# A change to a kernel

A Trainium2 kernel in Tile for eight cores. Each change is traced through the code before it is run; then its result is given, and at the end why.

## The inputs

From the reference program:

~~~python
kernel_name = 'mk_adj_preln_d2_adj_128_641b36'
def setup_float32(seed: int = 0):
    np.random.seed(seed)
    _w = jnp.asarray
    def _rec_inputs():
        import jax
        import jax.numpy as jnp
        _gk = jax.random.key(0)
        x = -0.003407 + 1.001 * jax.random.normal(jax.random.fold_in(_gk, 1), (3327, 128), jnp.float32)
        _a = jax.random.bernoulli(jax.random.fold_in(_gk, 2), 0.00961827, (3327, 3327))
        _a = jnp.logical_or(_a, jnp.swapaxes(_a, -1, -2))
        _a = jnp.logical_or(_a, jnp.eye(3327, dtype=bool))
        _af = _a.astype(jnp.float32)
        _af = _af * jax.random.uniform(jax.random.fold_in(_gk, 3), (3327, 3327), jnp.float32, 0.05, 1)
        adj = _af
        return x, adj
    x, adj = _rec_inputs()
    def _L0_gnn_setup():
        import jax, jax.numpy as jnp
        import numpy as np
        N = 1024
        IN_DIM = 128
        OUT_DIM = 128
        HEADS = 4
        def _gatv2_head(x, A_shape, w1, w2, a, Wlin):
            x1 = x @ w1
            x2 = x @ w2
            E = jax.nn.leaky_relu(x1[:, None, :] + x2[None, :, :], negative_slope=0.01)
            s = E @ a
            s = jnp.tanh(s / 8.0) * 8.0
            s = jnp.exp(s) * A_shape
            s = s / jnp.sum(s, axis=-1, keepdims=True)
            out = s @ x @ Wlin.T
            return jax.nn.leaky_relu(out, negative_slope=0.01)
        key = jax.random.key(0)
        ks = jax.random.split(key, 7)
        x = jax.random.normal(ks[0], (N, IN_DIM), dtype=jnp.float32)
        A_shape = jax.random.uniform(ks[1], (N, N), dtype=jnp.float32)
        w1 = jax.random.normal(ks[2], (HEADS, IN_DIM, OUT_DIM), dtype=jnp.float32)
        w2 = jax.random.normal(ks[3], (HEADS, IN_DIM, OUT_DIM), dtype=jnp.float32)
        a = jax.random.normal(ks[4], (HEADS, OUT_DIM), dtype=jnp.float32)
        Wlin = jax.random.normal(ks[5], (HEADS, OUT_DIM, IN_DIM), dtype=jnp.float32) * (1.0 / np.sqrt(IN_DIM))
        w = jax.random.normal(ks[6], (OUT_DIM * HEADS, OUT_DIM), dtype=jnp.float32)
        return {'x': x, 'A_shape': A_shape, 'w1': w1, 'w2': w2, 'a': a, 'Wlin': Wlin, 'w': w}
    _L0_gnn_all = _L0_gnn_setup()
    _L0_gnn_in = {k: v for k, v in _L0_gnn_all.items() if k in ('w1', 'w2', 'a', 'Wlin', 'w', )}
    del _L0_gnn_all
    def _L1_gnn_setup():
        import jax, jax.numpy as jnp
        import numpy as np
        N = 8192
        IN_DIM = 128
        OUT_DIM = 128
        EDGE_P = 0.002
        key = jax.random.key(0)
        k1, k2, k3, k4 = jax.random.split(key, 4)
        H = jax.random.normal(k1, (N, IN_DIM), dtype=jnp.float32)
        A = (jax.random.uniform(k2, (N, N)) < EDGE_P).astype(jnp.float32)
        limit = np.sqrt(6.0 / (IN_DIM + OUT_DIM)).astype(np.float32)
        W = jax.random.uniform(k3, (OUT_DIM, IN_DIM), minval=-limit, maxval=limit, dtype=jnp.float32)
        bound = 1.0 / np.sqrt(IN_DIM)
        b = jax.random.uniform(k4, (OUT_DIM,), minval=-bound, maxval=bound, dtype=jnp.float32)
        return {'H': H, 'A': A, 'W': W, 'b': b}
    _L1_gnn_all = _L1_gnn_setup()
    _L1_gnn_in = {k: v for k, v in _L1_gnn_all.items() if k in ('W', 'b', )}
    del _L1_gnn_all
    return {
        "x": x,
        "adj": adj,
        "L0_gnn_w1": _L0_gnn_in["w1"],
        "L0_gnn_w2": _L0_gnn_in["w2"],
        "L0_gnn_a": _L0_gnn_in["a"],
        "L0_gnn_Wlin": _L0_gnn_in["Wlin"],
        "L0_gnn_w": _L0_gnn_in["w"],
        "L1_gnn_W": _L1_gnn_in["W"],
        "L1_gnn_b": _L1_gnn_in["b"],
    }
def setup_inputs():
    return {k: jnp.asarray(v).astype(jnp.bfloat16) for k, v in setup_float32(0).items()}
~~~

## The kernel

This version passes the check below. Lines that stand in the diff are not repeated here, as marked.

~~~python
import numpy as np
import ml_dtypes
import concourse.bass as bass
from concourse import mybir
# ... lines 5 to 10 stand in the diff
N = 3327
D = 128
H = 4
C = 104
NB = 32
R = 416
RT = 4
# ... lines 18 to 23 stand in the diff
    ap = ap.unsqueeze(axis)
    shape = list(ap.shape)
    shape[axis] = n
    return ap.broadcast_to(shape)
def kernel(tc, ins, outs):
    nc = tc.nc
    x, adj = ins["x"], ins["adj"]
    out = outs[0]
# ... lines 32 to 146 stand in the diff
            nc.vector.tensor_copy(x1T[:, h, :], ps[:, 0:R])
            for q in range(8):
                ps = PP.tile([128, 512], F32, name="pfx")
                nc.tensor.matmul(ps[:, 0:R], w2[:, h, :], hT[:, q * R:(q + 1) * R], start=True, stop=True)
                nc.vector.tensor_copy(x2T[:, h, q * R:(q + 1) * R], ps[:, 0:R])
        with tc.For_i(0, NP, 1) as ip:
            ST = P.tile([C, NB, 128], BF, name="STf")
            with tc.For_i(0, 32, 1) as r:
                sc = PP.tile([C, H, NB], F32, name="pfs")
                th = P.tile([C, H, NB], F32, name="thf")
                for h in range(H):
                    b1 = P.tile([128, 1], F32, name="b1f")
                    nc.vector.tensor_copy(b1[:], x1T[:, h, bass.ds(ip * 32 + r, 1)])
                    z = P.tile([128, NB * C], BF, name="zf", bufs=2)
                    nc.scalar.activation(z[:], x2T[:, h, :], AF.Identity, bias=b1[:])
                    nc.vector.scalar_tensor_tensor(z[:], z[:], ALPHA, z[:], OP.mult, OP.max)
                    for b in range(NB):
                        nc.tensor.matmul(sc[:, h, b:b + 1], z[:, b * C:(b + 1) * C], aT[:, h:h + 1], start=True, stop=True)
                nc.scalar.activation(th[:], sc[:], AF.Tanh, scale=0.125)
                nc.scalar.activation(th[:], th[:], AF.Exp, scale=8.0)
                col = nc.snap((r // 16) * 64 + r % 16)
                for h in range(H):
                    nc.vector.tensor_tensor(ST[:, :, bass.ds(col + 16 * h, 1)],
                                            th[:, h, :].unsqueeze(2), AT[:, :, bass.ds(ip * 32 + r, 1)], OP.mult)
            pn = PP.tile([128, 512], F32, name="pfx")
            for b in range(NB):
# ... lines 173 to 192 stand in the diff
            nc.tensor.matmul(ps[:], wlT[:, h, :], numT[:, h, :], start=True, stop=True)
            zl = P.tile([128, R], F32, name="zl", bufs=2)
            nc.scalar.mul(zl[:], ps[:], ALPHA)
            nc.vector.tensor_tensor(lh[:, h, :], ps[:], zl[:], OP.max)
        px = PP.tile([C, RT, D], F32, name="px")
        for t in range(RT):
            for h in range(H):
                nc.tensor.matmul(px[:, t, :], lh[:, h, t * C:(t + 1) * C], wo[:, h, :], start=(h == 0), stop=(h == H - 1))
        xn = P.tile([C, RT, D], F32, name="xn")
        nc.vector.tensor_tensor(xn[:], px[:], xo[:], OP.add)
        st = P.tile([C, RT, 6], F32, name="st2")
        mv = P.tile([C, RT, 2], F32, name="mv2")
        ve = P.tile([C, RT], F32, name="ve2")
        rs = P.tile([C, RT], F32, name="rs2")
        nm = P.tile([C, RT], F32, name="nm2")
        mh = P.tile([C, RT], F32, name="mh2")
        nc.vector.memset(mh[:], -0.5)
        for t in range(RT):
            nc.vector.bn_stats(st[:, t, :], xn[:, t, :])
            nc.vector.bn_aggr(mv[:, t, :], st[:, t, :])
        nc.vector.tensor_scalar(ve[:], mv[:, :, 1], EPS, None, OP.add)
        nc.gpsimd.tensor_tensor(rs[:], ve[:], mh[:], OP.pow)
        nc.vector.scalar_tensor_tensor(nm[:], mv[:, :, 0], -1.0, rs[:], OP.mult, OP.mult)
        h2 = P.tile([C, RT, D], BF, name="h2")
        for t in range(RT):
            nc.scalar.activation(h2[:, t, :], xn[:, t, :], AF.Relu, bias=nm[:, t:t + 1], scale=rs[:, t:t + 1])
        ps = PP.tile([128, R], BF, name="pt")
        for t in range(RT):
            nc.tensor.transpose(ps[:, t * C:(t + 1) * C], h2[:, t, :], ident[0:C, 0:C])
        h2T = P.tile([128, R], BF, name="h2T")
        nc.vector.tensor_copy(h2T[:], ps[:])
        zs = P.tile([128, RT * D], BF, name="zs")
        nc.vector.memset(zs[:], 0.0)
        ph = PP.tile([C, RT, D], F32, name="px")
        for t in range(RT):
            nc.tensor.matmul(ph[:, t, :], h2T[:, t * C:(t + 1) * C], wgT[:], start=True, stop=False)
            nc.tensor.matmul(ph[:, t, :], ones[0:1, 0:C], brow[:], start=False, stop=True)
        for t in range(RT):
            nc.vector.tensor_scalar(zs[0:C, t * D:(t + 1) * D], ph[:, t, :], dinv[:, t:t + 1], None, OP.mult)
        za = P.tile([128, 8, RT * D], BF, name="za")
        with tc.collective(replica_groups=[list(range(8))], shared_outs=[za[:]], sems=1) as cc:
# ... lines 234 to 244 stand in the diff
        nc.vector.tensor_tensor(y[:], py[:], zs[0:C, :].rearrange("p (t d) -> p t d", t=RT), OP.add)
        for t in range(RT):
            nc.scalar.activation(y[:, t, :], y[:, t, :], AF.Relu, scale=dinv[:, t:t + 1])
        nc.vector.tensor_tensor(yo[0:C, :].rearrange("p (t d) -> p t d", t=RT), y[:], xn[:], OP.add)
        ya = P.tile([128, 8, RT * D], BF, name="ya")
        with tc.collective(replica_groups=[list(range(8))], shared_outs=[ya[:]], sems=1) as cc:
            (recv,) = cc.sems
            cc.remote_dma_broadcast_einops(ya[:], yo[:], remote_sem=recv, repeat="R p f -> S p R f")
            cc.wait_inc(recv, 16, acquire=[ya[:]])
        yv = ya[0:C].rearrange("p r (t d) -> p (r t) d", d=D)
        nc.sync.dma_start(out=out[0:3 * C, :].rearrange("(b p) d -> p b d", p=C), in_=yv[:, 0:3, :])
        nc.scalar.dma_start(out=out[3 * C:R - 1, :], in_=yv[0:C - 1, 3, :])
        nc.sync.dma_start(out=out[R - 1:N, :].rearrange("(b p) d -> p b d", p=C), in_=yv[:, 4:NB, :])
~~~

## The check

Each version is built for the chip and then run in the instruction-level simulator with its race detector on. The run must end, and the outputs must be finite and agree with the reference within bounds. A version can fail by a data race, a semaphore race, a deadlock, NaN or inf, wrong values, a read of memory that it has not written, or a refusal by the build. The simulator fills memory that was never written with NaN and refuses most reads of bytes that still belong to an earlier tile. Tile gives a tile its slot at its first write; tiles of one tag take their slots in the order in which the code first writes them, while other ready work may be reordered; a deadlock over slots is found when the kernel is built.

## Change 1, to the kernel above

~~~diff
--- before.py
+++ after.py
@@ -5,6 +5,7 @@
 dt = mybir.dt
 OP = mybir.AluOpType
 AF = mybir.ActivationFunctionType
+E = mybir.EngineType
 BF = dt.bfloat16
 F32 = dt.float32
 PSUM = bass.MemoryType.PSUM
@@ -18,6 +19,11 @@
 NP = 13
 EPS = 1e-5
 ALPHA = 0.01
+SEG = 13
+NSEG = 8
+CAP = 64
+NF = 56
+WX = H * D
 def input_shard_spec():
     return {}
 def bc(ap, axis, n):
@@ -32,115 +38,554 @@
     pid = nc.partition_id()
     start = nc.snap(pid * R - ((pid + 7) // 8), min_val=0, max_val=N - R)
     ident_d = nc.inline_tensor(np.eye(128).astype(ml_dtypes.bfloat16), name="ident_c")
+    wt = np.zeros((C, 248), np.float32)
+    for p in range(C):
+        wt[p, 120 + p // SEG] = 2.0 ** (p % SEG)
+    wt_d = nc.inline_tensor(wt.astype(ml_dtypes.bfloat16), name="wt_c")
+    mkd = nc.dram_tensor("mkd", [NB * NSEG, R], F32)
+    x1d = nc.dram_tensor("x1d", [R, WX], BF)
+    p1d = nc.dram_tensor("p1d", [R, NB * H], BF)
+    ljd = nc.dram_tensor("ljd", [NP, NB, 2, CAP], BF)
+    lid = nc.dram_tensor("lid", [NP, NB, 2, CAP], BF)
     with tc.tile_pool(name="keep", bufs=1) as K:
         ident = K.tile([128, 128], BF, name="ident")
-        nc.sync.dma_start(out=ident[:], in_=ident_d[:, :])
         AT = K.tile([C, NB, R], BF, name="AT")
         h1 = K.tile([C, NB, D + 2], BF, name="h1")
-        hT = K.tile([128, NB * C], BF, name="hT")
         hTo = K.tile([128, R], BF, name="hTo")
         xo = K.tile([C, RT, D], BF, name="xo")
         w1 = K.tile([128, H, D], BF, name="w1")
         w2 = K.tile([128, H, D], BF, name="w2")
         aT = K.tile([128, H], BF, name="aT")
+        a2 = K.tile([128, H, 2], BF, name="a2")
         wlT = K.tile([128, H, D], BF, name="wlT")
         wo = K.tile([128, H, D], BF, name="wo")
         wgT = K.tile([128, D], BF, name="wgT")
         brow = K.tile([1, D], BF, name="brow")
         ones = K.tile([128, 128], BF, name="ones")
+        onef = K.tile([128, 1], F32, name="onef")
         dinv = K.tile([C, RT], F32, name="dinv")
-        numN = K.tile([128, NP, D], BF, name="numN")
-        nc.vector.memset(ones[:], 1.0)
-        nc.vector.memset(h1[:, :, D:D + 2], 1.0)
-        with tc.tile_pool(name="pro", bufs=1) as P, tc.tile_pool(name="prop", bufs=2, space=PSUM) as PP:
-            xs = P.tile([C, NB + RT, D], BF, name="xs")
-            nc.sync.dma_start(out=xs[:, 0:4, :], in_=x[0:R, :].rearrange("(b p) d -> p b d", p=C))
-            nc.sync.dma_start(out=xs[:, 4:NB, :], in_=x[R - 1:N, :].rearrange("(b p) d -> p b d", p=C))
-            nc.sync.dma_start(out=xs[:, NB:, :], in_=x[bass.ds(start, R), :].rearrange("(b p) d -> p b d", p=C))
-            nc.scalar.dma_start(out=w2[:], in_=ins["L0_gnn_w2"][:, :, :].rearrange("h d f -> d h f"))
-            nc.scalar.dma_start(out=w1[:], in_=ins["L0_gnn_w1"][:, :, :].rearrange("h d f -> d h f"))
-            nc.scalar.dma_start(out=wo[:], in_=ins["L0_gnn_w"][:, :].rearrange("(h o) f -> o h f", o=D))
-            nc.scalar.dma_start(out=brow[:], in_=ins["L1_gnn_b"][:].unsqueeze(0))
-            wln = P.tile([128, H + 1, D], BF, name="wln")
-            nc.scalar.dma_start(out=wln[:, 0:H, :], in_=ins["L0_gnn_Wlin"][:, :, :].rearrange("h o d -> o h d"))
-            nc.scalar.dma_start(out=wln[:, H, :], in_=ins["L1_gnn_W"][:, :])
-            an = P.tile([H, D], BF, name="an")
-            nc.scalar.dma_start(out=an[:], in_=ins["L0_gnn_a"][:, :])
-            An = P.tile([C, RT, NB * C], BF, name="An")
-            nc.vector.memset(An[:, :, R:R + 1], 0.0)
+        nnz = K.tile([1, 1], F32, name="nnz")
+        flag = K.tile([1, 1], dt.int32, name="flag")
+        cnt = K.tile([128, 2 * 4], F32, name="cnt")
+        prow = K.tile([128, 1], F32, name="prow")
+        idk = K.tile([128, 128], F32, name="idk")
+        numT = K.tile([128, H, R], BF, name="numT")
+        with tc.tile_pool(name="xsp", bufs=1) as X, tc.tile_pool(name="lst", bufs=1) as Z:
+            XS = [[X.tile([128, 8, WX], BF, name=f"xs{v}{g}") for g in range(4)] for v in range(2)]
+            nc.vector.memset(cnt[:], 0.0)
+            PL = [X.tile([128, 2, NB, H], BF, name=f"pl{v}") for v in range(2)]
+            with tc.manual_schedule(engines={E.PE, E.Activation, E.DVE, E.Pool, E.SP}):
+                ed = Edges(tc, Z, locals())
+                with (tc.tile_pool(name="pro", bufs=1) as P,
+                      tc.tile_pool(name="prop", bufs=2, space=PSUM) as PP):
+                    prologue(tc, ins, start, P, PP, ed, locals())
+                edge_scores(tc, ed, locals())
+        fl = nc.values_load(flag[0:1, 0:1], min_val=0, max_val=1)
+        with tc.If(fl != 0):
+            dense_scores(tc, ident, AT, h1, hTo, w1, w2, aT, numT)
+        layer_tail(tc, out, ident, AT, ones, xo, wlT, wo, wgT, brow, dinv, numT)
+def prologue(tc, ins, start, P, PP, ed, v):
+    nc = tc.nc
+    x, adj = ins["x"], ins["adj"]
+    (ident, AT, h1, hTo, xo, w1, w2, aT, a2, wlT, wo, wgT, brow, ones, onef, dinv, nnz, prow, idk, XS, PL) = [
+        v[k] for k in "ident AT h1 hTo xo w1 w2 aT a2 wlT wo wgT brow ones onef dinv nnz prow idk XS PL".split()]
+    mkd, x1d, p1d = v["mkd"], v["x1d"], v["p1d"]
+    An = P.tile([C, RT, NB * C], BF, name="An")
+    nc.vector.memset(An[:, :, R:R + 1], 0.0)
+    rows = adj[bass.ds(start, R), :].rearrange("(t p) c -> p t c", p=C)
+    xs = P.tile([C, NB + RT, D], BF, name="xs")
+    wt = P.tile([C, 248], BF, name="wt")
+    nc.sync.dma_start(out=ident[:], in_=v["ident_d"][:, :])
+    nc.scalar.dma_start(out=xs[:, 4:NB, :], in_=x[R - 1:N, :].rearrange("(b p) d -> p b d", p=C))
+    nc.sync.dma_start(out=xs[:, 0:4, :], in_=x[0:R, :].rearrange("(b p) d -> p b d", p=C))
+    nc.sync.dma_start(out=An[:, :, 0:R], in_=rows[:, :, 0:R])
+    nc.scalar.dma_start(out=An[:, :, R + 1:2 * R], in_=rows[:, :, R:2 * R - 1])
+    nc.sync.dma_start(out=wt[:], in_=v["wt_d"][:, :])
+    nc.sync.dma_start(out=An[:, :, 2 * R:4 * R], in_=rows[:, :, 2 * R - 1:4 * R - 1])
+    nc.scalar.dma_start(out=xs[:, NB:, :], in_=x[bass.ds(start, R), :].rearrange("(b p) d -> p b d", p=C))
+    for q in range(2, 4):
+        nc.sync.dma_start(out=An[:, :, 2 * R * q:2 * R * (q + 1)], in_=rows[:, :, 2 * R * q - 1:2 * R * (q + 1) - 1])
+    nc.sync.dma_start(out=w1[:], in_=ins["L0_gnn_w1"][:, :, :].rearrange("h d f -> d h f"))
+    nc.sync.dma_start(out=w2[:], in_=ins["L0_gnn_w2"][:, :, :].rearrange("h d f -> d h f"))
+    an = P.tile([H, D], BF, name="an")
+    nc.sync.dma_start(out=an[:], in_=ins["L0_gnn_a"][:, :])
+    wln = P.tile([128, H + 1, D], BF, name="wln")
+    nc.sync.dma_start(out=wln[:, 0:H, :], in_=ins["L0_gnn_Wlin"][:, :, :].rearrange("h o d -> o h d"))
+    nc.sync.dma_start(out=wln[:, H, :], in_=ins["L1_gnn_W"][:, :])
+    nc.sync.dma_start(out=wo[:], in_=ins["L0_gnn_w"][:, :].rearrange("(h o) f -> o h f", o=D))
+    nc.sync.dma_start(out=brow[:], in_=ins["L1_gnn_b"][:].unsqueeze(0))
+    nc.vector.memset(ones[:], 1.0)
+    nc.vector.memset(onef[:], 1.0)
+    nc.vector.memset(h1[:, :, D:D + 2], 1.0)
+    nc.gpsimd.iota(prow[:], [[0, 1]], base=0, channel_multiplier=1, allow_small_or_imprecise_dtypes=True)
+    nc.gpsimd.iota(idk[:], [[1, 128]], base=0, channel_multiplier=0, allow_small_or_imprecise_dtypes=True)
+    nc.vector.tensor_scalar(idk[:], idk[:], float(2 ** SEG), None, OP.mult)
+    nb = NB + RT
+    st = P.tile([C, nb, 6], F32, name="st")
+    mv = P.tile([C, nb, 2], F32, name="mv")
+    rs = P.tile([C, nb], F32, name="rs")
+    ve = P.tile([C, nb], F32, name="ve")
+    nm = P.tile([C, nb], F32, name="nm")
+    mh = P.tile([C, nb], F32, name="mh")
+    ho = P.tile([C, RT, D], BF, name="ho")
+    nc.vector.memset(mh[:], -0.5)
+    chunk = [range(NB, nb)] + [range(8 * k, 8 * k + 8) for k in range(4)]
+    def stats(k):
+        r = chunk[k]
+        for b in r:
+            nc.vector.bn_stats(st[:, b, :], xs[:, b, :])
+        for b in r:
+            nc.vector.bn_aggr(mv[:, b, :], st[:, b, :])
+        e = slice(r[0], r[-1] + 1)
+        nc.vector.tensor_scalar(ve[:, e], mv[:, e, 1], EPS, None, OP.add)
+        nc.gpsimd.tensor_tensor(rs[:, e], ve[:, e], mh[:, e], OP.pow)
+    def shift(k):
+        r = chunk[k]
+        e = slice(r[0], r[-1] + 1)
+        nc.vector.scalar_tensor_tensor(nm[:, e], mv[:, e, 0], -1.0, rs[:, e], OP.mult, OP.mult)
+    def norm(b):
+        dst = h1[:, b, 0:D] if b < NB else ho[:, b - NB, :]
+        nc.scalar.activation(dst, xs[:, b, :], AF.Relu, bias=nm[:, b:b + 1], scale=rs[:, b:b + 1])
+    def norm_pool(b):
+        nc.gpsimd.tensor_scalar(h1[:, b, 0:D], xs[:, b, :], rs[:, b:b + 1], nm[:, b:b + 1], OP.mult, OP.add)
+    mks = P.tile([128, 2, R], F32, name="mks")
+    nzc = P.tile([C, 16], F32, name="nzc")
+    pm = [None]
+    mks_of = {}
+    def masks(q):
+        if q % 8 == 0:
+            pm[0] = PP.tile([128, R], F32, name="pm")
+        for k in range(2):
+            b = 2 * q + k
+            o = 120 - 8 * (b % 16)
+            nc.tensor.matmul(pm[0][:], wt[:, o:o + 128], mks_of[q][:, k, :], start=(b % 16 == 0), stop=(b % 16 == 15))
+        if q % 8 == 7:
+            half = q // 8
+            nc.vector.tensor_copy(mks[:, half, :], pm[0][:])
+            nc.sync.dma_start(out=mkd[half * 128:(half + 1) * 128, :], in_=mks[:, half, :])
+    stats(1)
+    for q in range(16):
+        ps = PP.tile([C, 2, R], BF, name="pat", tag="pt", bufs=3)
+        for k in range(2):
             for t in range(RT):
-                rows = adj[bass.ds(start + t * C, C), :]
-                nc.sync.dma_start(out=An[:, t, 0:R], in_=rows[:, 0:R])
-                nc.scalar.dma_start(out=An[:, t, R + 1:], in_=rows[:, R:N])
-            nb = NB + RT
-            st = P.tile([C, nb, 6], F32, name="st")
-            mv = P.tile([C, nb, 2], F32, name="mv")
-            rs = P.tile([C, nb], F32, name="rs")
-            ve = P.tile([C, nb], F32, name="ve")
-            nm = P.tile([C, nb], F32, name="nm")
-            mh = P.tile([C, nb], F32, name="mh")
-            nc.vector.memset(mh[:], -0.5)
-            for b in range(nb):
-                nc.vector.bn_stats(st[:, b, :], xs[:, b, :])
-                nc.vector.bn_aggr(mv[:, b, :], st[:, b, :])
-            nc.vector.tensor_scalar(ve[:], mv[:, :, 1], EPS, None, OP.add)
-            nc.gpsimd.tensor_tensor(rs[:], ve[:], mh[:], OP.pow)
-            nc.vector.scalar_tensor_tensor(nm[:], mv[:, :, 0], -1.0, rs[:], OP.mult, OP.mult)
-            ho = P.tile([C, RT, D], BF, name="ho")
-            for b in range(nb):
-                dst = h1[:, b, 0:D] if b < NB else ho[:, b - NB, :]
-                nc.vector.tensor_scalar(dst, xs[:, b, :], rs[:, b:b + 1], nm[:, b:b + 1], OP.mult, OP.add)
-            nc.vector.tensor_scalar(h1[:, :, 0:D], h1[:, :, 0:D], 0.0, None, OP.max)
-            nc.vector.tensor_scalar(ho[:], ho[:], 0.0, None, OP.max)
-            nc.vector.tensor_copy(xo[:], xs[:, NB:, :])
-            for q in range(4):
-                ps = PP.tile([128, 8 * C], BF, name="ptr")
-                for k in range(8):
-                    nc.tensor.transpose(ps[:, k * C:(k + 1) * C], h1[:, 8 * q + k, 0:D], ident[0:C, 0:C])
-                nc.scalar.copy(hT[:, 8 * q * C:8 * (q + 1) * C], ps[:])
-            ps = PP.tile([128, 8 * C], BF, name="ptr")
-            for k in range(RT):
-                nc.tensor.transpose(ps[:, k * C:(k + 1) * C], ho[:, k, :], ident[0:C, 0:C])
-            nc.scalar.copy(hTo[:], ps[:, 0:R])
-            ps = PP.tile([128, (H + 1) * D], BF, name="ptr")
-            for k in range(H + 1):
-                nc.tensor.transpose(ps[:, k * D:(k + 1) * D], wln[:, k, :], ident[:])
-            nc.scalar.copy(wlT[:], ps[:, 0:H * D])
-            nc.scalar.copy(wgT[:], ps[:, H * D:])
-            ps = PP.tile([128, H], BF, name="ptr")
-            nc.tensor.transpose(ps[:], an[:], ident[0:H, 0:H])
-            nc.scalar.copy(aT[:], ps[:])
-            for q in range(NB // 2):
-                ps = PP.tile([C, 2, R], BF, name="pat")
-                for k in range(2):
-                    for t in range(RT):
-                        b = 2 * q + k
-                        nc.tensor.transpose(ps[:, k, t * C:(t + 1) * C], An[:, t, b * C:(b + 1) * C], ident[0:C, 0:C])
-                if q % 2:
-                    nc.scalar.copy(AT[:, 2 * q:2 * q + 2, :], ps[:])
-                else:
-                    nc.vector.tensor_copy(AT[:, 2 * q:2 * q + 2, :], ps[:])
-            pd = PP.tile([C, RT], F32, name="pd")
-            for t in range(RT):
-                for b in range(NB):
-                    nc.tensor.matmul(pd[:, t:t + 1], AT[:, b, t * C:(t + 1) * C], ones[0:C, 0:1], start=(b == 0), stop=(b == NB - 1))
-            dg = P.tile([C, RT], F32, name="dg")
-            pos = P.tile([C, RT], F32, name="pos")
-            dp = P.tile([C, RT], F32, name="dp")
-            nc.vector.tensor_scalar(dg[:], pd[:], 1.0, None, OP.add)
-            nc.vector.tensor_scalar(pos[:], dg[:], 0.0, None, OP.is_gt)
-            nc.vector.tensor_tensor(dg[:], dg[:], pos[:], OP.mult)
-            nc.vector.tensor_scalar(dp[:], pos[:], -1.0, 1.0, OP.mult, OP.add)
-            nc.vector.tensor_tensor(dg[:], dg[:], dp[:], OP.add)
-            nc.gpsimd.tensor_tensor(dp[:], dg[:], mh[:, 0:RT], OP.pow)
-            nc.vector.tensor_tensor(dinv[:], dp[:], pos[:], OP.mult)
-        dense_scores(tc, AT, h1, hT, hTo, w1, w2, aT, numN)
-        layer_tail(tc, out, ident, AT, ones, xo, wlT, wo, wgT, brow, dinv, numN)
-def dense_scores(tc, AT, h1, hT, hTo, w1, w2, aT, numN):
+                b = 2 * q + k
+                nc.tensor.transpose(ps[:, k, t * C:(t + 1) * C], An[:, t, b * C:(b + 1) * C], ident[0:C, 0:C])
+        nc.scalar.copy(AT[:, 2 * q:2 * q + 2, :], ps[:])
+        mk = P.tile([C, 2, R], BF, name="mk", bufs=4)
+        mks_of[q] = mk
+        nc.vector.tensor_scalar(mk[:], AT[:, 2 * q:2 * q + 2, :], 0.0, 0.0, OP.not_equal, OP.add, accum_out=nzc[:, q:q + 1])
+        if q >= 2:
+            masks(q - 2)
+        if q == 0:
+            stats(2)
+        if q == 1:
+            shift(1)
+            stats(0)
+        if q == 3:
+            shift(2)
+            stats(3)
+        if q == 5:
+            shift(0)
+            stats(4)
+        if q == 6:
+            shift(3)
+        if q == 8:
+            shift(4)
+        if q in (7, 9, 11):
+            for b in chunk[{7: 0, 9: 1, 11: 2}[q]]:
+                norm(b)
+        if q in (9, 12):
+            for b in chunk[{9: 3, 12: 4}[q]]:
+                norm_pool(b)
+    masks(14)
+    masks(15)
+    ps = PP.tile([128, H], BF, name="ptr", tag="pt", bufs=3)
+    nc.tensor.transpose(ps[:], an[:], ident[0:H, 0:H])
+    nc.scalar.copy(aT[:], ps[:])
+    for k in range(2):
+        nc.scalar.copy(a2[:, :, k], ps[:])
+    wa = P.tile([128, 2, H], BF, name="wa")
+    pss = []
+    for u, w in enumerate((w1, w2)):
+        ps = PP.tile([128, H, D], BF, name="ptr", tag="pt", bufs=3)
+        for h in range(H):
+            nc.tensor.transpose(ps[:, h, :], w[:, h, :], ident[:])
+        wT = P.tile([128, H, D], BF, name="wT", bufs=2)
+        nc.scalar.copy(wT[:], ps[:])
+        pss.append(wT)
+    ps = PP.tile([128, 8 * C], BF, name="ptr", tag="pt", bufs=3)
+    for k in range(RT):
+        nc.tensor.transpose(ps[:, k * C:(k + 1) * C], ho[:, k, :], ident[0:C, 0:C])
+    nc.scalar.copy(hTo[:], ps[:, 0:R])
+    for u in range(2):
+        pa = PP.tile([128, H], F32, name="px2")
+        for h in range(H):
+            nc.tensor.matmul(pa[:, h:h + 1], pss[u][:, h, :], aT[:, h:h + 1], start=True, stop=True)
+        nc.scalar.mul(wa[:, u, :], pa[:], ALPHA)
+    x1 = P.tile([C, RT, WX], BF, name="x1")
+    p1 = P.tile([C, RT, NB, H], BF, name="p1")
+    for t in range(RT):
+        pw = PP.tile([C, 512], F32, name="px2")
+        nc.tensor.matmul(pw[:], hTo[:, t * C:(t + 1) * C], w1[:].rearrange("d h f -> d (h f)"), start=True, stop=True)
+        if t % 2:
+            nc.scalar.copy(x1[:, t, :], pw[:])
+        else:
+            nc.vector.tensor_copy(x1[:, t, :], pw[:])
+    nc.sync.dma_start(out=x1d[:, :].rearrange("(t p) f -> p t f", p=C), in_=x1[:])
+    pq = PP.tile([C, RT, H], F32, name="px2")
+    for t in range(RT):
+        nc.tensor.matmul(pq[:, t, :], hTo[:, t * C:(t + 1) * C], wa[:, 0, :], start=True, stop=True)
+    for t in range(RT):
+        nc.vector.tensor_copy(p1[:, t, :, :], bc(pq[:, t, :], 1, NB))
+    nc.sync.dma_start(out=p1d[:, :].rearrange("(t p) f -> p t f", p=C), in_=p1[:].rearrange("p t b h -> p t (b h)"))
+    for q in (2, 3):
+        nc.vector.tensor_scalar(h1[:, 8 * q:8 * q + 8, 0:D], h1[:, 8 * q:8 * q + 8, 0:D], 0.0, None, OP.max)
+    def nodes(q):
+        ps = PP.tile([128, 8 * C], BF, name="ptr", tag="pt", bufs=3)
+        for k in range(8):
+            nc.tensor.transpose(ps[:, k * C:(k + 1) * C], h1[:, 8 * q + k, 0:D], ident[0:C, 0:C])
+        hT = P.tile([128, 8 * C], BF, name="hTq", bufs=2)
+        nc.scalar.copy(hT[:], ps[:])
+        pl = PP.tile([C, 8, H], F32, name="pd2", bufs=1)
+        for k in range(8):
+            pw = PP.tile([C, 512], F32, name="px2")
+            nc.tensor.matmul(pw[:], hT[:, k * C:(k + 1) * C], w2[:].rearrange("d h f -> d (h f)"), start=True, stop=True)
+            if k % 2 and q == 0:
+                nc.vector.tensor_copy(XS[0][q][0:C, k, :], pw[:])
+            else:
+                nc.scalar.copy(XS[0][q][0:C, k, :], pw[:])
+            nc.tensor.matmul(pl[:, k, :], hT[:, k * C:(k + 1) * C], wa[:, 1, :], start=True, stop=True)
+        nc.sync.dma_start(out=XS[1][q][0:C, :, :], in_=XS[0][q][0:C, :, :])
+        for u in range(2):
+            nc.scalar.copy(PL[u][0:C, :, 8 * q:8 * q + 8, :], bc(pl[:], 1, 2))
+    gen = ed.compact([0], ed.load([0]), lambda shape: PP.tile(shape, BF, name="ptr", tag="pt", bufs=3))
+    nodes(0)
+    for _ in gen:
+        pass
+    for q in range(1, 4):
+        nodes(q)
+    ps = PP.tile([128, (H + 1) * D], BF, name="ptr", tag="pt", bufs=3)
+    for k in range(H + 1):
+        nc.tensor.transpose(ps[:, k * D:(k + 1) * D], wln[:, k, :], ident[:])
+    nc.scalar.copy(wlT[:].rearrange("p h d -> p (h d)"), ps[:, 0:H * D])
+    nc.scalar.copy(wgT[:], ps[:, H * D:])
+    pdeg = PP.tile([C, RT + 1], F32, name="pm")
+    for t in range(RT):
+        for b in range(NB):
+            nc.tensor.matmul(pdeg[:, t:t + 1], AT[:, b, t * C:(t + 1) * C], ones[0:C, 0:1], start=(b == 0), stop=(b == NB - 1))
+    dg = P.tile([C, RT], F32, name="dg")
+    pos = P.tile([C, RT], F32, name="pos")
+    dp = P.tile([C, RT], F32, name="dp")
+    nz1 = P.tile([C, 1], F32, name="nz1")
+    def degrees():
+        nc.vector.tensor_copy(xo[:], xs[:, NB:, :])
+        nc.vector.reduce_sum(nz1[:], nzc[:], axis=mybir.AxisListType.X)
+        pnz = PP.tile([1, 1], F32, name="pm")
+        nc.tensor.matmul(pnz[:], nz1[:], onef[0:C], start=True, stop=True)
+        nc.vector.tensor_copy(nnz[:], pnz[:])
+        nc.vector.tensor_scalar(dg[:], pdeg[:, 0:RT], 1.0, None, OP.add)
+        nc.vector.tensor_scalar(pos[:], dg[:], 0.0, None, OP.is_gt)
+        nc.vector.tensor_tensor(dg[:], dg[:], pos[:], OP.mult)
+        nc.vector.tensor_scalar(dp[:], pos[:], -1.0, 1.0, OP.mult, OP.add)
+        nc.vector.tensor_tensor(dg[:], dg[:], dp[:], OP.add)
+        nc.gpsimd.tensor_tensor(dp[:], dg[:], mh[:, 0:RT], OP.pow)
+        nc.vector.tensor_tensor(dinv[:], dp[:], pos[:], OP.mult)
+    degrees()
+class Edges:
+    def __init__(self, tc, P, v):
+        nc = self.nc = tc.nc
+        self.P = P
+        self.mkd, self.ljd, self.lid, self.ident, self.idk, self.cnt = [v[k] for k in "mkd ljd lid ident idk cnt".split()]
+        self.ioJ = P.tile([128, C], BF, name="ioJ")
+        self.ioI = P.tile([128, 16, NB], BF, name="ioI")
+        nc.gpsimd.iota(self.ioJ[:], [[1, C]], base=0, channel_multiplier=0, allow_small_or_imprecise_dtypes=True)
+        nc.gpsimd.iota(self.ioI[:], [[1, 16], [0, NB]], base=C, channel_multiplier=0, allow_small_or_imprecise_dtypes=True)
+        self.JE = P.tile([128, NP + 1, NB], F32, name="JE")
+        self.IE = P.tile([128, NP + 1, NB], BF, name="IE")
+    def load(self, tl):
+        nc = self.nc
+        mk = self.P.tile([128, len(tl), 128], F32, name="cmk%d" % len(tl))
+        for u, t in enumerate(tl):
+            np_ = min(2, NP - 2 * t) * 64
+            if np_ < 128:
+                nc.vector.memset(mk[np_:, u, :], 0.0)
+            for q in range(np_ // 64):
+                for w in range(2):
+                    a = (2 * t + q) * 32 + w * 16
+                    p0 = q * 64 + w * 32
+                    nc.sync.dma_start(out=mk[p0:p0 + 32, u, :].rearrange("p (s i) -> p s i", i=16),
+                                      in_=self.mkd[:, a:a + 16].rearrange("(b s) i -> b s i", s=NSEG))
+        return mk
+    def compact(self, tl, mk, psum):
+        nc, P = self.nc, self.P
+        n = len(tl)
+        i32 = dt.int32
+        TT, TS, STT = nc.vector.tensor_tensor, nc.vector.tensor_scalar, nc.vector.scalar_tensor_tensor
+        def T(s, shape, d=F32):
+            return P.tile([128, n] + shape, d, name=s + str(n))
+        F, CF, K2, d16, mf, p2, rem = [T(s, [NF]) for s in "F CF K2 d16 mf p2 rem".split()]
+        ki, eb = T("ki", [NF], i32), T("eb", [NF], i32)
+        Y, X2, FC = T("Y", [6, 16]), T("X2", [16]), T("FC", [CAP])
+        ky = T("ky", [128])
+        STT(ky[:], mk[:], 0.0, bc(self.idk[:], 1, n), OP.is_gt, OP.mult)
+        TT(ky[:], ky[:], mk[:], OP.add)
+        yield
+        for u in range(n):
+            for r in range(NF // 8):
+                f8 = F[:, u, 8 * r:8 * r + 8]
+                nc.vector.max(f8, ky[:, u, :])
+                if r + 1 < NF // 8:
+                    nc.vector.match_replace(ky[:, u, :], f8, ky[:, u, :], 0.0)
+                yield
+        def split(key, ki, mf, d16):
+            nc.vector.tensor_copy(ki, key)
+            TS(ki, ki, 2 ** SEG - 1, None, OP.bitwise_and)
+            nc.vector.tensor_copy(mf, ki)
+            TT(d16, key, mf, OP.subtract)
+            TS(d16, d16, 16.0 / 2 ** SEG, -126.0, OP.mult, OP.add)
+        def top(mf, d16, eb, p2, code):
+            TS(eb, mf.bitcast(i32), 23, None, OP.logical_shift_right)
+            TS(p2.bitcast(i32), mf.bitcast(i32), 0x7F800000, None, OP.bitwise_and)
+            TT(code, d16, eb, OP.add)
+            STT(code, mf, 0.0, code, OP.is_gt, OP.mult)
+        split(F[:], ki[:], mf[:], d16[:])
+        yield
+        top(mf[:], d16[:], eb[:], p2[:], CF[:])
+        yield
+        TT(rem[:], mf[:], p2[:], OP.subtract)
+        TT(K2[:], F[:], p2[:], OP.subtract)
+        STT(K2[:], rem[:], 0.0, K2[:], OP.is_gt, OP.mult)
+        yield
+        for u in range(n):
+            nc.vector.max(X2[:, u, 0:8], K2[:, u, :])
+            nc.vector.match_replace(K2[:, u, :], X2[:, u, 0:8], K2[:, u, :], 0.0)
+            nc.vector.max(X2[:, u, 8:16], K2[:, u, :])
+            yield
+        mx, dx, px = [T(s, [16]) for s in "mx dx px".split()]
+        kx, ex = T("kx", [16], i32), T("ex", [16], i32)
+        split(X2[:], kx[:], mx[:], dx[:])
+        yield
+        for lv in range(5):
+            top(mx[:], dx[:], ex[:], px[:], Y[:, :, 1 + lv, :])
+            if lv < 4:
+                TT(mx[:], mx[:], px[:], OP.subtract)
+            yield
+        nc.vector.tensor_copy(FC[:, :, 0:40], CF[:, :, 0:40])
+        nc.vector.tensor_copy(Y[:, :, 0, :], CF[:, :, 40:56])
+        yield
+        for u in range(n):
+            yv = Y[:, u].rearrange("p a b -> p (a b)")
+            for r in range(3):
+                f8 = FC[:, u, 40 + 8 * r:48 + 8 * r]
+                nc.vector.max(f8, yv)
+                if r < 2:
+                    nc.vector.match_replace(yv, f8, yv, 0.0)
+                yield
+        ci, lo, sg = [T(s, [CAP], i32) for s in "ci lo sg".split()]
+        lj, li, vd = [T(s, [CAP], BF) for s in "lj li vd".split()]
+        TS(ci[:], FC[:], 1.0, None, OP.subtract)
+        TS(lo[:], ci[:], 15, None, OP.bitwise_and)
+        TS(sg[:], ci[:], 8, None, OP.logical_shift_right)
+        STT(lj[:], sg[:], float(SEG), lo[:], OP.mult, OP.add)
+        yield
+        TS(ci[:], ci[:], 4, 15, OP.logical_shift_right, OP.bitwise_and)
+        TS(li[:], ci[:], float(C), None, OP.add)
+        for u, t in enumerate(tl):
+            for q in range(min(2, NP - 2 * t)):
+                a = 2 * t + q
+                for w in range(2):
+                    p0 = q * 64 + w * 32
+                    nc.sync.dma_start(out=self.ljd[a, :, w, :], in_=lj[p0:p0 + 32, u, :])
+                    nc.sync.dma_start(out=self.lid[a, :, w, :], in_=li[p0:p0 + 32, u, :])
+        yield
+        for u, t in enumerate(tl):
+            TS(vd[:, u, :], FC[:, u, :], 0.5, 0.0, OP.is_gt, OP.add, accum_out=self.cnt[:, t:t + 1])
+            m = min(2, NP - 2 * t)
+            for src, dst in ((lj, self.JE), (li, self.IE)):
+                pt = psum([128, 2, 2, NB])
+                for w in range(2):
+                    e = slice(64 * w, 64 * w + 64)
+                    nc.tensor.transpose(pt[e].rearrange("p q v b -> p (q v b)"), src[:, u, :], self.ident[:])
+                for w in range(2):
+                    e = slice(64 * w, 64 * w + 64)
+                    nc.vector.tensor_copy(dst[e, 2 * t:2 * t + m, :], pt[e, 0:m, w, :])
+                yield
+DVE_RELU = (5, 13)
+def edge_scores(tc, ed, v):
+    nc = tc.nc
+    (AT, h1, a2, XS, PL, x1d, p1d, ident, prow, cnt, onef, nnz, flag, numT) = [
+        v[k] for k in "AT h1 a2 XS PL x1d p1d ident prow cnt onef nnz flag numT".split()]
+    with (tc.tile_pool(name="em", bufs=1, reuse_waits="tile") as P,
+          tc.tile_pool(name="ez", bufs=2, space=PSUM) as PZ,
+          tc.tile_pool(name="eo", bufs=1, space=PSUM) as PO):
+        ev = []
+        def at(t, fn):
+            ev.append((t, len(ev), fn))
+        G = [dict() for _ in range(NP)]
+        U = 16
+        OJ = []
+        def lists(ip):
+            OH = G[ip]["OH"] = P.tile([128, NB, 2, CAP], BF, name="OH", bufs=2)
+            ohf = OH[:].rearrange("p b v s -> p (b v s)")
+            nc.sync.dma_start(out=ohf[0:C], in_=ed.ljd[ip].rearrange("b v s -> (b v s)").partition_broadcast(C))
+            nc.sync.dma_start(out=ohf[C:C + 16], in_=ed.lid[ip].rearrange("b v s -> (b v s)").partition_broadcast(16))
+        def onehot(ip):
+            ohf = G[ip]["OH"][:].rearrange("p b v s -> p (b v s)")
+            nc.vector.tensor_scalar(ohf[0:C + 16], ohf[0:C + 16], prow[0:C + 16], None, OP.is_equal)
+        def linrows(ip):
+            for w in range(2):
+                a = ip * 32 + w * 16
+                nc.sync.dma_start(out=PL[ip % 2][C:C + 16, w].rearrange("p b h -> p (b h)"), in_=p1d[a:a + 16, :])
+        def xrows(ip, g):
+            for w in range(2):
+                a = ip * 32 + w * 16
+                nc.sync.dma_start(out=XS[w][g][C:C + 16, :, :], in_=bc(x1d[a:a + 16, :], 1, 8))
+        def coljs(ip, b0, b1):
+            if ip < 2 and b0 == 0:
+                OJ.append(P.tile([128, NB, 128], BF, name=f"OJ{ip}"))
+                nc.gpsimd.memset(OJ[ip][:, :, C:], 0.0)
+            for b in range(b0, b1):
+                nc.gpsimd.tensor_scalar(OJ[ip % 2][:, b, 0:C], ed.ioJ[:], ed.JE[:, ip, b:b + 1], None, OP.is_equal)
+        def z(ip, u):
+            g, h = u // H, u % H
+            OH = G[ip]["OH"]
+            pz = G[ip]["z", u] = PZ.tile([128, 8, 2, CAP], F32, name="pz")
+            for k in range(8):
+                for w in range(2):
+                    nc.tensor.matmul(pz[:, k, w, :], XS[w][g][0:C + 16, k, h * D:(h + 1) * D], OH[0:C + 16, 8 * g + k, w, :],
+                                     start=True, stop=True)
+        def relu(ip, u):
+            Rt = G[ip]["R", u] = P.tile([128, 8, 128], BF, name="Rt", bufs=5)
+            src = G[ip]["z", u][:].rearrange("p k v s -> p k (v s)")
+            if u in DVE_RELU:
+                nc.vector.tensor_scalar(Rt[:], src, 1.0 - ALPHA, 0.0, OP.mult, OP.max)
+            else:
+                nc.scalar.activation(Rt[:], src, AF.Relu, scale=1.0 - ALPHA)
+        def lin(ip, g):
+            if g == 0:
+                G[ip]["psc"] = PO.tile([128, NB, 2, H], F32, name="psc")
+            for k in range(8):
+                b = 8 * g + k
+                nc.tensor.matmul(G[ip]["psc"][:, b, :, :], G[ip]["OH"][0:C + 16, b].rearrange("p v s -> p (v s)"),
+                                 PL[ip % 2][0:C + 16, :, b, :], start=(b == 0), stop=False)
+        def score(ip, u):
+            g, h = u // H, u % H
+            for k in range(8):
+                b = 8 * g + k
+                nc.tensor.matmul(G[ip]["psc"][:, b, :, h], G[ip]["R", u][:, k, :], a2[:, h, :],
+                                 start=False, stop=(b == NB - 1 and h == H - 1))
+        def weights(ip):
+            th = P.tile([128, H, NB], F32, name="th", bufs=2)
+            se = G[ip]["se"] = P.tile([128, H, NB], BF, name="se", bufs=2)
+            for w in range(2):
+                e = slice(64 * w, 64 * w + 64)
+                nc.scalar.activation(th[e], G[ip]["psc"][e, :, w, :].rearrange("e b h -> e h b"), AF.Tanh, scale=0.125)
+            nc.scalar.activation(se[:], th[:], AF.Exp, scale=8.0)
+        def rowis(ip):
+            OI = G[ip]["OI"] = P.tile([128, 16, NB], BF, name="OI", bufs=2)
+            nc.vector.tensor_tensor(OI[:], bc(ed.IE[:, ip, :], 1, 16), ed.ioI[:], OP.is_equal)
+        def spread(ip):
+            T = G[ip]["T"] = P.tile([128, H, 16, NB], BF, name="T", bufs=2)
+            nc.vector.tensor_tensor(T[:], bc(G[ip]["OI"][:], 1, H), bc(G[ip]["se"][:], 2, 16), OP.mult)
+        def scat(ip, g, w):
+            Tf = G[ip]["T"][:].rearrange("e h i b -> e (h i) b")
+            e = slice(64 * w, 64 * w + 64)
+            pst = G[ip]["pst", g, w] = PO.tile([128, 8, H * 16], F32, name="pst", bufs=2)
+            for k in range(8):
+                nc.tensor.matmul(pst[:, k, :], OJ[ip % 2][e, 8 * g + k, :], Tf[e, :, 8 * g + k], start=True, stop=True)
+        def adjm(ip, g, w):
+            if w == 0:
+                G[ip]["ST", g] = P.tile([C, 8, 2, H, 16], BF, name="ST", bufs=3)
+            a = ip * 32 + w * 16
+            nc.vector.tensor_tensor(G[ip]["ST", g][:, :, w], G[ip]["pst", g, w][0:C].rearrange("j k (h i) -> j k h i", h=H),
+                                    bc(AT[:, 8 * g:8 * g + 8, a:a + 16], 2, H), OP.mult)
+        def num(ip, g):
+            if g == 0:
+                G[ip]["pn"] = PO.tile([128, D + 1], F32, name="pn")
+            for k in range(8):
+                b = 8 * g + k
+                nc.tensor.matmul(G[ip]["pn"][:], G[ip]["ST", g][:, k].rearrange("j v h i -> j (v h i)"), h1[:, b, 0:D + 1],
+                                 start=(b == 0), stop=(b == NB - 1))
+        def quot(ip):
+            pn = G[ip]["pn"]
+            rc = P.tile([128, 1], F32, name="rc", bufs=2)
+            nN = G[ip]["nN"] = P.tile([128, D], BF, name="nN", bufs=2)
+            nc.vector.reciprocal(rc[:], pn[:, D:D + 1])
+            nc.vector.tensor_scalar(nN[:], pn[:, 0:D], rc[:], None, OP.mult)
+        def turn(ip):
+            ps = PO.tile([128, 2, H, 16], BF, name="pst", bufs=2)
+            nc.tensor.transpose(ps[:].rearrange("p v h i -> p (v h i)"), G[ip]["nN"][:], ident[:])
+            for w in range(2):
+                a = ip * 32 + w * 16
+                nc.vector.tensor_copy(numT[:, :, a:a + 16], ps[:, w])
+        def psum(shape):
+            return PO.tile(shape, BF, name="pst", bufs=2)
+        for ip in range(NP):
+            o = U * ip
+            for u in range(U):
+                at(o + u, lambda ip=ip, u=u: z(ip, u))
+                at(o + u + 0.5, lambda ip=ip, u=u: relu(ip, u))
+                at(o + u + (2.6 if u else 3.4), lambda ip=ip, u=u: score(ip, u))
+            for g in range(4):
+                at(o + 4 * g + (2.2 if g else 3.2), lambda ip=ip, g=g: lin(ip, g))
+            if ip + 1 < NP:
+                at(o + 3.7, lambda ip=ip: lists(ip + 1))
+                at(o + 3.8, lambda ip=ip: linrows(ip + 1))
+                at(o + 9.5, lambda ip=ip: onehot(ip + 1))
+                for g in range(4):
+                    at(o + 4 * g + 4.3, lambda ip=ip, g=g: xrows(ip + 1, g))
+            for b in range(0, NB, 4):
+                at(o + 4 + b * 0.4, lambda ip=ip, b=b: coljs(ip, b, b + 4))
+            at(o + 12.2, lambda ip=ip: rowis(ip))
+            n = o + U
+            at(n + 1.9, lambda ip=ip: weights(ip))
+            at(n + 3.5, lambda ip=ip: spread(ip))
+            for g in range(4):
+                for w in range(2):
+                    t = n + 5.1 + 1.2 * (2 * g + w)
+                    at(t, lambda ip=ip, g=g, w=w: scat(ip, g, w))
+                    at(t + 0.2, lambda ip=ip, g=g, w=w: adjm(ip, g, w))
+                at(n + 5.1 + 1.2 * (2 * g + 1) + 1.3, lambda ip=ip, g=g: num(ip, g))
+            at(n + 15.4, lambda ip=ip: quot(ip))
+            at(n + 17.2, lambda ip=ip: turn(ip))
+        def pieces(tl, t0, t1, count):
+            s = {}
+            def begin():
+                s["mk"] = ed.load(tl)
+                s["gen"] = ed.compact(tl, s["mk"], psum)
+            at(t0, begin)
+            for k in range(count):
+                at(t0 + 3 + (t1 - t0 - 3) * k / count, lambda: next(s["gen"], None))
+            def rest():
+                for _ in s["gen"]:
+                    pass
+            at(t1, rest)
+        pieces([1], -0.5, 18.5, 32)
+        pieces([2, 3], 19.0, 50.5, 45)
+        pieces([4, 5], 51.0, 82.5, 45)
+        pieces([6], 83.0, 120.0, 32)
+        def check():
+            vs = P.tile([128, 1], F32, name="vs")
+            nc.vector.reduce_sum(vs[:], cnt[:], axis=mybir.AxisListType.X)
+            pf = PO.tile([1, 1], F32, name="pst", bufs=2)
+            nc.tensor.matmul(pf[:], vs[:], onef[:], start=True, stop=True)
+            fd = P.tile([1, 1], F32, name="fd")
+            nc.vector.tensor_tensor(fd[:], nnz[:], pf[:], OP.not_equal)
+            nc.vector.tensor_copy(flag[:], fd[:])
+        at(130.0, check)
+        at(-1.0, lambda: (lists(0), linrows(0), [xrows(0, g) for g in range(4)], onehot(0)))
+        for _, _, fn in sorted(ev, key=lambda e: e[:2]):
+            fn()
+def dense_scores(tc, ident, AT, h1, hTo, w1, w2, aT, numT):
     nc = tc.nc
     with tc.tile_pool(name="fb", bufs=1) as P, tc.tile_pool(name="fbp", bufs=2, space=PSUM) as PP:
         x2T = P.tile([128, H, NB * C], BF, name="x2T")
         x1T = P.tile([128, H, R], F32, name="x1T")
+        hT = P.tile([128, NB * C], BF, name="hT")
+        for b in range(NB):
+            pt = PP.tile([128, C], BF, name="pft")
+            nc.tensor.transpose(pt[:], h1[:, b, 0:D], ident[0:C, 0:C])
+            nc.vector.tensor_copy(hT[:, b * C:(b + 1) * C], pt[:])
         for h in range(H):
             ps = PP.tile([128, 512], F32, name="pfx")
             nc.tensor.matmul(ps[:, 0:R], w1[:, h, :], hTo[:], start=True, stop=True)
@@ -173,20 +618,18 @@
                 nc.tensor.matmul(pn[:, 0:D + 1], ST[:, b, :], h1[:, b, 0:D + 1], start=(b == 0), stop=(b == NB - 1))
             rc = P.tile([128, 1], F32, name="rcf")
             nc.vector.reciprocal(rc[:], pn[:, D:D + 1])
-            nc.vector.tensor_scalar(numN[:, bass.ds(ip, 1), :].rearrange("p a d -> p (a d)"), pn[:, 0:D], rc[:], None, OP.mult)
-def layer_tail(tc, out, ident, AT, ones, xo, wlT, wo, wgT, brow, dinv, numN):
+            nN = P.tile([128, D], BF, name="nNf")
+            nc.vector.tensor_scalar(nN[:], pn[:, 0:D], rc[:], None, OP.mult)
+            pt = PP.tile([128, 2, H, 16], BF, name="pft")
+            nc.tensor.transpose(pt[:].rearrange("p v h i -> p (v h i)"), nN[:], ident[:])
+            for w in range(2):
+                for h in range(H):
+                    nc.vector.tensor_copy(numT[:, h, bass.ds(ip * 32 + w * 16, 16)], pt[:, w, h, :])
+def layer_tail(tc, out, ident, AT, ones, xo, wlT, wo, wgT, brow, dinv, numT):
     nc = tc.nc
     with tc.tile_pool(name="tail", bufs=1) as P, tc.tile_pool(name="tailp", bufs=2, space=PSUM) as PP:
-        numT = P.tile([128, H, R], BF, name="numT")
-        for q in range(2):
-            n = 7 if q == 0 else 6
-            ps = PP.tile([128, 7, 128], BF, name="pt")
-            for k in range(n):
-                nc.tensor.transpose(ps[:, k, :], numN[:, 7 * q + k, :], ident[:])
-            dst = numT[:, :, q * 224:q * 224 + n * 32].rearrange("d h (k v i) -> d k v h i", v=2, i=16)
-            src = ps[:, 0:n, :].rearrange("d k (v h i) -> d k v h i", v=2, h=H)
-            for v in range(2):
-                nc.vector.tensor_copy(dst[:, :, v], src[:, :, v])
+        identf = P.tile([128, 128], F32, name="identf")
+        nc.vector.tensor_copy(identf[:], ident[:])
         lh = P.tile([128, H, R], BF, name="lh")
         for h in range(H):
             ps = PP.tile([128, R], F32, name="po")
@@ -234,11 +677,14 @@
             (recv,) = cc.sems
             cc.remote_dma_broadcast_einops(za[:], zs[:], remote_sem=recv, repeat="R p f -> S p R f")
             cc.wait_inc(recv, 16, acquire=[za[:]])
+        py = PP.tile([128, R], F32, name="py")
+        for b in range(NB):
+            nc.tensor.matmul(py[:], za[0:C, b // 4, (b % 4) * D:(b % 4 + 1) * D], AT[:, b, :], start=(b == 0), stop=(b == NB - 1))
+        yT = P.tile([128, R], F32, name="yT")
+        nc.vector.tensor_copy(yT[:], py[:])
         py = PP.tile([C, RT, D], F32, name="py")
         for t in range(RT):
-            for b in range(NB):
-                nc.tensor.matmul(py[:, t, :], AT[:, b, t * C:(t + 1) * C], za[0:C, b // 4, (b % 4) * D:(b % 4 + 1) * D],
-                                 start=(b == 0), stop=(b == NB - 1))
+            nc.tensor.transpose(py[:, t, :], yT[:, t * C:(t + 1) * C], identf[:])
         y = P.tile([C, RT, D], F32, name="y")
         yo = P.tile([128, RT * D], BF, name="yo")
         nc.vector.memset(yo[:], 0.0)
~~~

### Trace

1. The hunks in order.
 - Constants: `E`, `SEG=13`, `NSEG=8`, `CAP=64`, `NF=56`, `WX=512`.
 - `kernel`: DRAM scratch `mkd`, `x1d`, `p1d`, `ljd`, `lid`; pools `keep`, `xsp`, `lst`; a manual schedule; a fallback under `tc.If(fl != 0)`.
 - `prologue`: loads, norms, masks, projections. PSUM tags `pt` (3), `pm` (2), `px2` (2), `pd2` (1).
 - `Edges`: bit masks to lists of at most 64 edges.
 - `edge_scores`: timed events. PSUM `pz` (2), `psc`, `pst` (2), `pn`.
 - `dense_scores`: builds `hT` itself, writes `numT`.
 - `layer_tail`: takes `numT`; the product is formed transposed, then turned in fp32.

2. PSUM space. `prologue`: 3+2+2+1 = 8 banks; `pat` is 2·416·2 = 1664 B, one bank. `edge_scores`: `pz` is 8·2·64·4 = 4096 B, two banks, twice = 4; `psc` (32·2·4·4 = 1024 B) 1; `pst` (2048 B) 2; `pn` 1: 8 in all. Each `z` matmul writes 256 B within one bank. Fallback: three tags twice, 6. Tail: `po`, `px`, `pt`, `py` twice, 8; both `py` shapes fit one bank. Fits.

3. SBUF space, per partition. `keep` is about 46 KiB (`AT` 26624, `h1` 8320, `numT` 3328), `xsp` 65536+1024, `lst` under 20 KiB, `pro` about 66 KiB (`An` 26624, `xs` 9216, `mk` 6656, `x1` 4096). `em` is about 62 KiB (`OH` 16384, `OJ` 16384, `Rt` 10240, `T` 8192, `ST` 6144). The peak is near 200 KiB at the outside, against about 208 usable by the Trainium skill's SBUF page; listing the rest of `pro` (`mks` 3328, `hTq` 3328, `wT` 2048, `wln` 1280, `p1` 1024, `st` 864) adds up to 60 KiB rather than 66, so about 192. Fits.

4. Masks. `wt[p, 120 + p // SEG] = 2.0 ** (p % SEG)`, slice `o = 120 - 8*(b%16)`: b=0 takes 120:248, b=15 takes 0:128. Output row is 8·(b%16)+p//13, so `mkd` row is 8b+s. Values reach 8191, exact. Each `pm` half begins with `start` at b%16==0 and is copied after 15. The `An` columns: 0:416, zero at 416, 417:832 from 416:831, then 832:1664, 1664:2496, 2496:3328 ending at 3327. Complete.

5. Codes. Key = k·8192+mask, k = 16s+i, below 2^20, hence exact and unique. `d16` = 16k−126; exponent bits 127+j give code 16k+1+j. Then `lo` = j, `sg` = s, `lj` = 13s+j, `li` = 104+i. Is an empty slot harmful? FC=0 gives ci=−1, `lj` near 2.2e8, `li` 119. No column one-hot matches, so `OJ` is zero there and the finite score is discarded. It closes on `ed.JE[:, ip, b:b + 1], None, OP.is_equal`.

6. Capacity. Density is about 0.019, so a cell of 104×16 holds about 32 edges, 48 with the diagonal, spread 5.5. Occupied segments run to about 41 on a diagonal cell, below 56; the surplus enters the 24 slots from `Y`. A rare overflow makes `nnz` differ from the sum of `cnt` and sets `flag`. `cnt` is zeroed; for t=6 partitions 64 up come from `memset(mk[np_:, ...], 0.0)`. Dropped edges are therefore caught and the dense path recomputes all of `numT`. Its trace: `pt` is [128,(v h i)], and `col` in the loop is 64·(r//16)+r%16+16h, the same order.

7. List readiness. `lists(2)` is at 19.7, after `pieces([1])` ends at 18.5. `lists(4)` at 51.7 follows 50.5; `lists(8)` at 115.7 follows 82.5; `lists(12)` at 179.7 follows 120. `check` at 130 follows 120. `JE` for ip=2 is first read at 36. Every writer precedes its reader in the text. `ljd`, `lid`, `mkd`, `x1d` and `p1d` are raw DRAM tensors, and write and read are both issued from SP. The DMA page of the Trainium skill says the same queue does not order them; the order must come from waits that the framework adds for DRAM dependencies. The printed lines neither show nor contradict this; it remains the main uncertainty.

8. Overwrites by DMA. `xrows(ip+1,g)` at o+4g+4.3 follows the last reader z(ip,4g+3) at o+4g+3 and precedes z(ip+1,4g). `linrows(ip+1)` at o+3.8 overwrites `PL` last read by `lin(ip-1,3)` at o−1.8. `OH` of ip+1 takes the slot of ip−1, last read at o−1. Rows 0:104 of `XS[0]`, `XS[1]` and `PL` are written in `nodes`, rows 104:120 by DMA, and readers stop at `C + 16`. No unwritten row is read.

9. Accumulation in `psc`. `lin` b=0 has `start`, clearing the bits of the whole bank by the Trainium skill's PSUM page; later b overwrite since their bits are clear. Does a score reach its column before `lin`? g=0: `lin` 3.2, score u=0 at 3.4. g=1: 6.2, then 6.6. g=3: 14.2, then 14.6. No. Next `lin` g=0 is at o+19.2, after `weights` at o+17.9 has read, so one buffer suffices. The columns are 0.01·linear plus 0.99·relu, which is the leaky ReLU; `weights` picks column w for partitions 64w on.

10. Can the manual order deadlock over slots? `pst`: scat and adjm are 0.2 apart, and `compact` allocates, transposes and copies within one event, so at most two are live; `turn` at n+17.2 lies outside the scat window n+5.1 to n+13.5. `Rt`: three live at most, of five. `ST`: freed 2.5 after the first scat, three suffice. `pn`: `quot` n+15.4, next `num` n+23.6. In the prologue, mk(q) needs `masks(q-4)`, emitted at iteration q−2; `pt` waits for the copy three back. The third and fourth `pm` tiles (`pdeg`, `pnz`) follow the copies of both halves. All releases precede in text, so no cycle closes.

11. Scatter. `OJ[e, 8g+k, :]` is [64,128] with columns 104 up memset; `Tf` is [64,64]. The w=0 and w=1 row tiles write separate `pst` tiles, as the row-tile warning asks. `coljs(ip)` starts at o+4, after `scat(ip-2)` ended at o−2.5. `ST` (v h i) and `numT[:, :, a:a + 16]` agree; a ends at 400+16 = 416.

12. Operands. GpSimd reads only SBUF. `adjm` and `fd` have one PSUM input. Compute operands begin at partition 0 or 64; only DMAs begin at 104. PSUM writes are by TensorE, with BF transposes into BF tiles and fp32 `yT` with fp32 `identf`. The `accum_out` columns are fp32. Legal by the printed lines.

13. Norm. `norm_pool` skips the ReLU for b=16..31; the DVE `max` over q=2,3 adds it before `nodes` and before any `num`. `shift(4)` at q=8 precedes q=12; `shift(0)` at q=5 precedes q=7. Values agree.

14. Tail. `py` = sum over b of za-block^T·AT, [128,416], one group in one bank; four transposes give [104,128] per t, the previous layout. `numT` is wholly written by `turn` (13·32 columns).

15. Weighing. No fault was met. The riskiest new access is the read of `ljd` by `lists`, closed in text order by `at(t1, rest)` ending before each `lists` from `lists(2)` on, and relying on tracked DRAM dependencies. The unusual `psc` group flags follow the chip's bit rule. The forecast is a pass.

Verdict before the run: it passes the check (chance of passing: 81 in 100).

### Result

The version passed the check.

## Why change 1 passed

A near version read memory that it had not written, or went out of bounds:

~~~text
concourse.bass_interp.WorkerFailure: Worker process crashed during simulation: 1 (exit code 1), 2 (exit code 1), 3 (exit code 1), 4 (exit code 1), 5 (exit code 1), 6 (exit code 1), 7 (exit code 1), 8 (exit code 1)
Worker 1 raised RuntimeError: Attempt to read data for sbuf tensor OJ_1293 (id: 130) accessed memory that's potentially conflicting with
- xs_205 (line 96, id: 43)
(The other workers' errors are in this exception's `raised`, and on stderr.)
~~~

From that version to this one:

~~~diff
--- before.py
+++ after.py
@@ -424,4 +424,5 @@
         G = [dict() for _ in range(NP)]
         U = 16
+        OJ = []
         def lists(ip):
             OH = G[ip]["OH"] = P.tile([128, NB, 2, CAP], BF, name="OH", bufs=2)
@@ -441,8 +442,9 @@
                 nc.sync.dma_start(out=XS[w][g][C:C + 16, :, :], in_=bc(x1d[a:a + 16, :], 1, 8))
         def coljs(ip, b0, b1):
-            if b0 == 0:
-                G[ip]["OJ"] = P.tile([128, NB, 128], BF, name="OJ", bufs=2)
+            if ip < 2 and b0 == 0:
+                OJ.append(P.tile([128, NB, 128], BF, name=f"OJ{ip}"))
+                nc.gpsimd.memset(OJ[ip][:, :, C:], 0.0)
             for b in range(b0, b1):
-                nc.gpsimd.tensor_scalar(G[ip]["OJ"][:, b, 0:C], ed.ioJ[:], ed.JE[:, ip, b:b + 1], None, OP.is_equal)
+                nc.gpsimd.tensor_scalar(OJ[ip % 2][:, b, 0:C], ed.ioJ[:], ed.JE[:, ip, b:b + 1], None, OP.is_equal)
         def z(ip, u):
             g, h = u // H, u % H
@@ -491,5 +493,5 @@
             pst = G[ip]["pst", g, w] = PO.tile([128, 8, H * 16], F32, name="pst", bufs=2)
             for k in range(8):
-                nc.tensor.matmul(pst[:, k, :], G[ip]["OJ"][e, 8 * g + k, :], Tf[e, :, 8 * g + k], start=True, stop=True)
+                nc.tensor.matmul(pst[:, k, :], OJ[ip % 2][e, 8 * g + k, :], Tf[e, :, 8 * g + k], start=True, stop=True)
         def adjm(ip, g, w):
             if w == 0:
~~~

The easiest place to break was the pad of the scatter's stationary operand. `scat` reads `OJ[ip % 2][e, 8 * g + k, :]`, all 128 columns, while `coljs` writes only `OJ[...][:, b, 0:C]`, columns 0 to 103. Columns 104 to 127 depend on `nc.gpsimd.memset(OJ[ip][:, :, C:], 0.0)`, issued at `b0 == 0`. Since `OJ` is now two tiles (`OJ0`, `OJ1`) allocated once, for `ip < 2`, that pad stays valid for all 13 passes; later passes rewrite only columns 0 to 103.

The near version took a fresh `OJ` tile every pass and had no memset. Its message says a read of `OJ_1293` touched bytes conflicting with `xs_205`. `xs` belongs to the prologue pool, closed before `em` opens. The unwritten pad therefore still held that earlier tile's bytes. The message does not name the reading instruction, but the matmul in `scat` is the only one in the code that reads `OJ`.

The deciding rule, from the stated check and the message, is that the simulator refuses most reads of bytes still belonging to an earlier tile, the read of `OJ` by this matmul among them. The stale columns would feed only output rows 104 to 127 of `pst`, and `adjm` reads `[0:C]`.

On a chip. No chip run of this version is shown, and a pass in the simulator leaves that open.

The trace in hindsight. The forecast was right. Step 11 decided it: "columns 104 up memset", though step 15 ranked `ljd` riskiest instead.

Checked again: step 10, "mk(q) needs `masks(q-4)`, emitted at iteration q−2". `if q >= 2: masks(q - 2)` emits `masks(q-4)` at iteration q−2, so that holds; and "`turn` at n+17.2 lies outside the scat window n+5.1 to n+13.5" holds against the next pass too: its scats begin at n+21.1.

Step 7 left DRAM ordering to unseen framework dependencies; the pass settles it for the simulator only. Step 3's SBUF total was partly estimated; the build settles that it fits.

To carry over. When a matmul reads a tile's full width but its producer fills only part, find the write covering the remainder, and check that tile reuse in a rotating pool keeps it valid.
